# A change to a kernel

A Trainium2 kernel in raw Bass. Each change is traced through the code before it is run; then its result is given, and at the end why.

## The inputs

From the reference program:

~~~python
kernel_name = 'mk_gnn_preln_d4_gnn_r64_153d70'
~~~

The reference program's inputs, by name, type and shape:

~~~text
x: float32 [50000, 128]
src: int32 [12500]
dst: int32 [12500]
edge_attr_128: float32 [12500, 128]
edge_weight: float32 [12500]
L0_gnn_W1: float32 [128, 128]
L0_gnn_b1: float32 [128]
L0_gnn_W2: float32 [128, 128]
L0_gnn_b2: float32 [128]
L0_gnn_W3: float32 [128, 128]
L0_gnn_b3: float32 [128]
L0_gnn_Wl: float32 [128, 128]
L0_gnn_bl: float32 [128]
L1_gnn_eps: float32 [1]
L1_gnn_W1: float32 [128, 256]
L1_gnn_b1: float32 [256]
L1_gnn_gamma1: float32 [256]
L1_gnn_beta1: float32 [256]
L1_gnn_W2: float32 [256, 128]
L1_gnn_b2: float32 [128]
L1_gnn_gamma2: float32 [128]
L1_gnn_beta2: float32 [128]
L2_gnn_W_h_weight: float32 [128, 128]
L2_gnn_W_h_bias: float32 [128]
L3_gnn_W1: float32 [128, 128]
L3_gnn_b1: float32 [128]
L3_gnn_W2: float32 [128, 128]
L3_gnn_b2: float32 [128]
~~~

## The kernel

This version passes the check below. Parts that the changes do not touch are left out, as marked.

~~~python
import concourse.bass as bass
from concourse import mybir
from contextlib import ExitStack
import collections
import itertools
import numpy as np
F32 = mybir.dt.float32
BF16 = mybir.dt.bfloat16
I32 = mybir.dt.int32
ALU = mybir.AluOpType
AF = mybir.ActivationFunctionType
P = 128
D = 128
N = 50000
E = 12500
NT = -(-E // P)
EP = NT * P
SUB = (4, 3)
IT = NT // sum(SUB)
GR = 4 * P
DG = -(-N // GR)
DR = DG * GR
TAILP = (N - (DG - 1) * GR) // 4
RG = -(-EP // GR)
RR = RG * GR
GROUPS = DG + 2 * RG
# ... lines 27 to 33 left out
def build(nc, x, src, dst, attr, ew, W01, b01, W02, b02, W03, b03, W0l, b0l, eps1, W11, b11, ga1, be1,
# ... lines 35 to 37 left out
    def sem(name):
        s = nc.alloc_semaphore(name=name)
        scopes[-1].append(s)
        return s
# ... lines 42 to 48 left out
    def sems(name, n):
        return [sem(f"{name}{i}") for i in range(n)]
    def after(eng, s, value):
        if not (isinstance(value, int) and value <= 0):
            eng.wait_ge(s, value)
    passed = sem("passed")
# ... lines 55 to 58 left out
    def sb(ctx, name, shape, dt=F32):
        return ctx.enter_context(nc.sbuf_tensor(name, shape, dt))
    def ps(ctx, name):
        return ctx.enter_context(nc.psum_tensor(name, [P, 512], F32))
    def dram(name, shape, dt=F32):
        return nc.dram_tensor(name, shape, dt, kind="Internal").ap()
    def column(v):
# ... lines 66 to 71 stand in the diff
        return i * sum(SUB) + b * SUB[0]
    node_tab = dram("node_tab", (N, 2))
    xd_tab = dram("xd_tab", (EP, D))
# ... lines 75 to 80 left out
    hin_tab = dram("hin_tab", (GROUPS * GR, D))
    y2_tab = dram("y2_tab", (GROUPS, P, 512))
# ... lines 83 to 85 left out
    ident = sb(top, "ident", [P, P])
# ... lines 87 to 91 left out
    w11 = sb(top, "w11", [P, 2 * D])
    w12 = sb(top, "w12", [P, 2, D])
# ... lines 94 to 116 left out
    maskd = sb(top, "maskd", [P, DG, 4])
    gram = sb(top, "gram", [P, 130])
    bn1 = sb(top, "bn1", [P, 4])
    bn2 = sb(top, "bn2", [P, 2])
    G = [sb(top, f"h_G{b}", [P, 4, D]) for b in range(2)]
    M = [sb(top, f"h_M{b}", [P, 4, D]) for b in range(2)]
    T = [sb(top, f"h_T{b}", [P, 4 * P]) for b in range(2)]
    Z = [sb(top, f"h_Z{b}", [P, 4, D]) for b in range(2)]
    PH = [ps(top, f"h_P{b}") for b in range(2)]
# ... lines 126 to 130 left out
    class Norm:
        def __init__(self, ctx, tag, widths, on_act=None):
# ... lines 133 to 181 left out
        def act_apply(self, act, j, b, rows, normed):
            act.wait_ge(self.shifted, j + 1)
            for k in range(self.widths(j)[b]):
                c = 4 * b + k
                last = nc.scalar.activation(normed[:, k, :], rows[:, k, :], AF.Relu, scale=self.rs[:, c:c + 1],
                                            bias=self.nm[:, c:c + 1])
            last.then_inc(self.normed, 1)
    def peeled(eng, n, body):
        body(0)
        with eng.Fori(1, n) as i:
            body(i)
# ... lines 193 to 198 left out
    class Hop:
# ... lines 200 to 217 left out
        def dve_messages(self, dve, i, b, features=None, features_in=None, own=None):
# ... lines 219 to 222 left out
            if self.kind == "own":
                weights, ends = own
# ... lines 225 to 239 left out
        def pe_turn(self, pe, i, b):
            n, use, t, nt = self.at(i, b)
            rows = M
            if self.kind == "walk":
                rows = G
# ... lines 245 to 283 left out
    PAIRS = DG // 2
    PG_S = 2 * D
    pg = ExitStack()
    PG = ps(pg, "PG")
    zeros3 = sb(pg, "zeros3", [3, P], BF16)
    ctx = phase()
# ... lines 290 to 293 left out
    chain, slots = [], []
# ... lines 295 to 305 left out
    GAP = {}
    for hop in hops[1:]:
        GAP[hop.h] = len(slots)
# ... lines 309 to 312 left out
    NS = len(chain)
# ... lines 314 to 319 left out
    def is_e(s):
        return chain[s] == "E"
    def width(s):
        return SUB if is_e(s) else (4, 4)
    def number(s):
        return chain[:s].count(chain[s])
    def e_before(s):
        return chain[:s].count("E")
    def d_before(s):
        return chain[:s].count("D")
    def x_need(s, b):
# ... lines 331 to 341 stand in the diff
    b3col = sb(ctx, "b3col", [P, 1])
    b3bc = sb(ctx, "b3bc", [P, P])
# ... lines 344 to 350 left out
    free_t = sb(ctx, "free_t", [NT, P], BF16)
# ... lines 352 to 357 left out
    io_a, io_b = sb(ctx, "io_a", [P, P], BF16), sb(ctx, "io_b", [P, 4 * DG], BF16)
    OH = 4
    oh_a = [sb(ctx, f"oh_a{k}", [P, P], BF16) for k in range(OH)]
    oh_b = [sb(ctx, f"oh_b{k}", [P, 4 * DG], BF16) for k in range(OH)]
    valid = sb(ctx, "valid", [P, 4])
    PN = ps(ctx, "n_P")
    two = lambda n, shape: [sb(ctx, f"a_{n}{b}", shape) for b in range(2)]
    X = [two(f"XR{k}_", [P, 4, D]) for k in range(RING)]
# ... lines 366 to 371 stand in the diff
    fill = XDW[0][:, :, :, :].rearrange("p b t d -> p (b t d)")[0:DG, :].rearrange("p (n c) -> p n c", c=2)
    sp_f, sp_r = (XDW[1][0:1, b, :, :] for b in range(2))
    HR, MH, FE = SN[0], R1, R2
    PA, P3 = [ps(ctx, f"a_PA{b}") for b in range(2)], [ps(ctx, f"a_P3{b}") for b in range(2)]
    ln1 = Norm(ctx, "a_ln1", lambda s: width(s), on_act="all")
    ln2 = Norm(ctx, "a_ln2", lambda s: width(s), on_act="all")
    sn, mn = Norm(ctx, "s_ln", SUB, on_act="all"), Norm(ctx, "m_ln", SUB, on_act="all")
    cleared, edges_in, filled, tab_init, weights_in, zeroed = (sem(n) for n in (
        "cleared", "edges_in", "filled", "tab_init", "weights_in", "zeroed"))
    consts_set, ident_set, iota_set, zeros3_set, ones_set = (sem(n) for n in (
        "consts_set", "ident_set", "iota_set", "zeros3_set", "ones_set"))
    src_cast, ids_cast, flags_set, runs_set, ends_got, carry_set, sums_set = (sem(n) for n in (
        "src_cast", "ids_cast", "flags_set", "runs_set", "ends_got", "carry_set", "sums_set"))
    src_turned, ids_turned, ends_turned, carry_turned, sums_turned = (sem(n) for n in (
        "src_turned", "ids_turned", "ends_turned", "carry_turned", "sums_turned"))
    src_set, deg_set, deg_root, own_set, params_set = (sem(n) for n in (
        "src_set", "deg_set", "deg_root", "own_set", "params_set"))
    keep_st, keep_ld = sem("keep_st"), sem("keep_ld")
    w_turned, w_copied, b3_set, w_prod, w3l_set, parts_set, split_in, split_late = (sem(n) for n in (
        "w_turned", "w_copied", "b3_set", "w_prod", "w3l_set", "parts_set", "split_in", "split_late"))
    dve_own, oh_set, oh_used = (sem(n) for n in ("dve_own", "oh_set", "oh_used"))
    slots_set, slot_got, row_set = sem("slots_set"), sems("slot_got", 4), sem("row_set")
    free_set, free_turned, free_out, free_st = sem("free_set"), sem("free_turned"), sem("free_out"), sem("free_st")
# ... lines 395 to 401 stand in the diff
    xd_got, xd_st, xd_ld, wd_set, m_x1_st, m_h_st, m_v = ([sems(f"xd_got{k}", 2) for k in range(2)], [sems(f"xd_st{k}", 2) for k in range(2)], sems("xd_ld", 4),
                                                                 sem("wd_set"), sems("m_x1_st", 4), sems("m_h_st", 2),
                                                                 sem("m_v"))
    feat_in, feat_pad, mh_st, mh_ones = sems("feat_in", 2), sem("feat_pad"), sems("mh_st", 2), sem("mh_ones")
# ... lines 406 to 408 left out
    padded = [(t, base) for t in (hin_tab, x1_tab) for base in (E0, S0)]
    padded += [(t, base) for t in msg_tab[1:] + step_tab + [last_tab] for base in (0, RR)]
    def dense_load(eng, table, g, tile, s):
        if g == DG - 1:
            eng.dma_start(tile[0:TAILP, :, :], table[g * GR:N, :].rearrange("(p j) d -> p j d", j=4)).then_inc(s, 16)
        else:
            eng.dma_start(tile[:, :, :], group_rows(table, g)).then_inc(s, 16)
    with nc.Block() as block:
        @block.sync
        def _(sp):
# ... lines 419 to 423 left out
            sp.dma_start(ef["ef_w"][0:FULL, :], ew[0:FULL * P].rearrange("(t p) -> t p", p=P)).then_inc(edges_in, 16)
            sp.dma_start(ed["ed_p"][0:1, 1:P], dst[0:P - 1].rearrange("(o p) -> o p", o=1)).then_inc(edges_in, 16)
            sp.wait_ge(filled, 1)
            sp.dma_start(node_tab[0:DG * 508, :].rearrange("(p c) o -> p c o", p=DG), fill[:, 0:508, :]).then_inc(tab_init, 16)
            sp.dma_start(node_tab[DG * 508:N, :].rearrange("(p c) o -> p c o", p=1), fill[0:1, 0:N - DG * 508, :]).then_inc(tab_init, 16)
            sp.wait_ge(flags_set, 1)
            sp.dma_start(keep_d.rearrange("o (t p) -> (o t) p", p=P), ef["ef_keep"][:, :]).then_inc(keep_st, 16)
            sp.wait_ge(parts_set, 1)
            for k, part in enumerate((sp_h, sp_m, sp_l)):
# ... lines 433 to 445 stand in the diff
                    dense_load(sp, x, 2 * number(s) + b, X[s % RING][b], x_in[s % RING][b])
            def e_rows(s, table, rows, ready, done):
                i = number(s)
                for b, nt in enumerate(SUB):
                    sp.wait_ge(ready, 2 * i + b + 1)
                    sp.dma_start(edge_rows(table, 0, first_tile(i, b), nt), rows[b][:, 0:nt, 0:D]).then_inc(done[b], 16)
            def step(s):
                if s:
                    for b in range(2):
                        hin_store(s - 1, b)
                if is_e(s):
                    e_rows(s, msg_tab[1], R1, r1_set, r1_st)
                for b in range(2):
                    sp.wait_ge(x1, 2 * s + b + 1)
                    x_load(s + RING, b)
                    if is_e(s):
                        i, nt = number(s), SUB[b]
                        sp.dma_start(edge_rows(x1_tab, E0, first_tile(i, b), nt), X1[b][:, 0:nt, :]).then_inc(x1_st[b], 16)
                    else:
                        sp.dma_start(group_rows(x1_tab, 2 * number(s) + b), X1[b][:, :, :]).then_inc(x1_st[b], 16)
                if is_e(s):
                    e_rows(s, msg_tab[2], R2, r2_set, r2_st)
            def xd_load(i):
                for b, nt in enumerate(SUB):
                    u = i % 2
                    if i < 2:
                        sp.wait_ge(sn.normed, 2 * (IT - 2 + i) + b + 1)
# ... lines 473 to 490 left out
            def m_store(i):
                for b, nt in enumerate(SUB):
                    sp.wait_ge(mn.normed, 2 * i + b + 1)
# ... lines 494 to 498 left out
            def it_stores(hop, i):
# ... lines 500 to 503 left out
                for b in range(2):
                    n, use, t, nt = hop.at(i, b)
                    if hop.h < 2:
                        sp.wait_ge(h_out, n + 1)
                        sp.dma_start(edge_rows(hop.store, RR, t, nt), RS[:, t:t + nt, :]).then_inc(h_st[b], 16)
# ... lines 509 to 511 left out
                    else:
                        sp.wait_ge(h_z, n + 1)
                        sp.dma_start(edge_rows(hin_tab, S0, t, nt), MH[b][:, 0:nt, 0:D]).then_inc(mh_st[b], 16)
# ... lines 515 to 524 left out
            for k, sl in enumerate(slots):
                for t, base in itertools.islice(tails, 2 if k > 2 else 0):
                    sp.dma_start(t[base + EP:base + RR, :].rearrange("(p j) d -> p j d", p=P), zrow[:, :, :]).then_inc(zeroed, 16)
                if sl.its:
                    for rows, part, which in itertools.islice(late_rows, 6):
                        sp.dma_start(rows, part[0:1, which, :]).then_inc(split_late, 16)
                if sl.its and sl.its[0] == (hops[0], 0):
                    raw_store(0)
                if k == GAP[2] + 1:
                    xd_load(0)
# ... lines 535 to 540 stand in the diff
                for hop, i in sl.its[1:]:
                    it_stores(hop, i)
                if k == GAP[1]:
                    sp.wait_ge(free_out, 1)
# ... lines 545 to 558 stand in the diff
        @block.gpsimd
        def _(pool):
# ... lines 561 to 564 left out
            nc.gpsimd.memset(ef["ef_w"][:, :], 0.0).then_inc(cleared, 1)
            nc.gpsimd.memset(ident[:, :], 0.0).then_inc(ident_set, 1)
# ... lines 567 to 574 left out
            nc.gpsimd.memset(valid[:, :], 1.0).then_inc(iota_set, 1)
# ... lines 576 to 591 left out
            for i in range(IT):
                s = E_STEP[i]
                for b, nt in enumerate(SUB):
                    t = first_tile(i, b)
                    after(pool, x1, 2 * (s - RING) + b + 1)
                    for j in range(nt):
                        pool.indirect_dma_start(out=X[s % RING][b][:, j, :], out_offset=None, in_=x[:, :],
                                                in_offset=bass.IndirectOffsetOnAxis(ap=src_i[:, t + j:t + j + 1], axis=0)).then_inc(x_got[s % RING][b], 16)
# ... lines 600 to 641 left out
        def _(pe):
            pe.wait_ge(ident_set, 2)
            pe.wait_ge(src_cast, 1)
            nc.tensor.transpose(PN[:, 0:NT], ef["ef_s"][:, :], ident[0:NT, 0:NT]).then_inc(src_turned, 1)
# ... lines 646 to 656 left out
            nc.tensor.transpose(PH[1][:, 2 * P:2 * P + NT], ef["ef_sw"][:, :], ident[0:NT, 0:NT])
            nc.tensor.transpose(PH[1][:, 3 * P:3 * P + NT], ef["ef_cn"][:, :], ident[0:NT, 0:NT]).then_inc(sums_turned, 1)
            pe.wait_ge(weights_in, 16 * N_LOADS)
            nc.tensor.transpose(P3[0][:, 0:P], w3[:, :], ident[:, :])
            nc.tensor.transpose(P3[0][:, P:2 * P], whs[:, :], ident[:, :]).then_inc(w_turned, 1)
# ... lines 662 to 667 left out
            def turn(s, b):
                pe.wait_ge(ln1.normed, 2 * s + b + 1)
                after(pe, e2, 2 * (s - 1) + b + 1)
                for k in range(width(s)[b]):
                    last = nc.tensor.transpose(PA[b][:, k * P:(k + 1) * P], rows_in(s, b)[:, k, :], ident[:, :])
                last.then_inc(t0, 1)
# ... lines 674 to 679 left out
            def back(s, b, which):
                i, nt = number(s), SUB[b]
                h, ready, turned = ((H1, e1, back1), (H2, e2, back2))[which]
# ... lines 683 to 688 left out
                for k in range(nt):
                    last = nc.tensor.transpose(PH[b][:, k * P:(k + 1) * P], h[b][:, k, :], ident[:, :])
                last.then_inc(turned, 1)
            def rows(s, b):
                nt = width(s)[b]
                pe.wait_ge(e2, 2 * s + b + 1)
                after(pe, x1, 2 * (s - 1) + b + 1)
                nc.tensor.matmul(P3[b][:, 0:nt * P], ones3[:, :], split_x1[:, 0:nt * P], start=True, stop=False)
# ... lines 697 to 709 stand in the diff
                    pe.wait_ge(h_z, n + 1)
                    for k in range(nt):
                        last = nc.tensor.matmul(PG[:, PG_S:PG_S + D + 1], MH[b][:, k, 0:D], MH[b][:, k, 0:D + 1], start=False, stop=False,
                                                skip_group_check=True)
# ... lines 714 to 731 left out
            for k, sl in enumerate(slots):
                s = sl.step
                ahead = HIST[s + 1] if s + 1 < HIST_SLOTS else ()
                for b in range(2):
                    turn(s, b)
                histogram(ahead[0:8])
                for b in range(2):
                    prod(s, b, 0)
# ... lines 740 to 745 stand in the diff
                        pe.wait_ge(mh_ones, 1)
                    hop_turn(hop, i)
# ... lines 748 to 750 left out
                if s == 0:
# ... lines 752 to 754 left out
                    nc.tensor.matmul(PG[:, 0:PG_S + D + 1], zeros3[:, :], split_x1[:, 0:PG_S + D + 1], start=True, stop=False)
                if is_e(s):
                    for b in range(2):
# ... lines 758 to 763 stand in the diff
                    rows(s, b)
                if is_e(s):
# ... lines 766 to 775 stand in the diff
        def _(act):
            loads = [(w3[:, :], W03[:, :]), (wl[:, :], W0l[:, :]), (whs[:, :], Wh[:, :]), (b3col[:, :], column(b03)),
                     (rbl[:, :], b0l.partition_broadcast(P)), (rbh[:, :], bh.partition_broadcast(P)),
                     (w01[:, :], W01[:, :]), (w02[:, :], W02[:, :]),
                     (w31[:, :], W31[:, :]), (w32[:, :], W32[:, :]), (w11[:, :], W11[:, :]),
                     (w12[:, :, :], W12.rearrange("(c p) n -> p c n", p=P)),
# ... lines 782 to 795 left out
            act.dma_start(ef["ef_w"][FULL:NT, 0:REST], ew[FULL * P:E].rearrange("(o p) -> o p", o=1)).then_inc(edges_in, 16)
# ... lines 797 to 803 left out
            nc.scalar.activation(b3bc[:, :], ident[:, :], AF.Identity, bias=b3col[:, :], scale=0.0).then_inc(b3_set, 1)
            act.wait_ge(w_turned, 1)
            nc.scalar.activation(w3t[:, :], P3[0][:, 0:P], AF.Copy)
            nc.scalar.activation(wht[:, :], P3[0][:, P:2 * P], AF.Copy).then_inc(w_copied, 1)
            act.wait_ge(w_prod, 1)
            nc.scalar.activation(w3l[:, :], P3[1][:, 0:P], AF.Copy).then_inc(w3l_set, 1)
# ... lines 810 to 818 left out
            def h0(s, b):
# ... lines 820 to 822 left out
                nc.scalar.activation(H0[b][:, 0:nt, :], PA[b][:, 0:nt * P], AF.Copy).then_inc(e0, 1)
            def h(s, b, which):
# ... lines 825 to 828 left out
                if s and is_e(s - 1):
                    act.wait_ge(back, 2 * number(s - 1) + b + 1)
# ... lines 831 to 838 stand in the diff
                after(act, r1_st[b], 16 * i)
                nc.scalar.activation(R1[b][:, 0:nt, 0:D], PH[b][:, 0:nt * P].rearrange("p (t d) -> p t d", d=D), AF.Copy).then_inc(r1_set, 1)
# ... lines 841 to 850 left out
            def it_rows(hop, i):
                for b in range(2):
# ... lines 853 to 858 left out
                    elif hop.h == 3:
# ... lines 860 to 862 left out
                        for k in range(nt):
                            last = nc.scalar.activation(MH[b][:, k, 0:D], PH[b][:, k * P:(k + 1) * P], AF.Identity,
# ... lines 865 to 868 left out
                ln1_apply(0, b)
            for k, sl in enumerate(slots):
# ... lines 871 to 876 stand in the diff
                    h(s, b, 0)
                if s:
                    hin(s - 1, 0)
                if s + 1 < NS:
# ... lines 881 to 885 left out
                if is_e(s):
                    for b in range(2):
                        r1_rows(s, b)
# ... lines 889 to 894 stand in the diff
                for hop, i in sl.its:
                    if hop.h == 0 and i + 1 < IT:
# ... lines 897 to 903 left out
                        m_apply(i - 1)
                if k == GAP[3]:
# ... lines 906 to 913 stand in the diff
            def step(ins):
                own[0] += 1
                ins.then_inc(dve_own, 1)
                dve.wait_ge(dve_own, own[0])
            dve.wait_ge(edges_in, 16 * 11)
            nc.vector.tensor_copy(ef["ef_s"][:, :], ed["ed_s"][:, :]).then_inc(src_cast, 1)
            nc.vector.tensor_copy(ef["ef_a"][:, :], ed["ed_a"][:, :])
            nc.vector.tensor_copy(ef["ef_n"][:, :], ed["ed_n"][:, :])
            step(nc.vector.tensor_copy(ef["ef_p"][:, :], ed["ed_p"][:, :]))
            nc.vector.tensor_tensor(ef["ef_keep"][:, :], ef["ef_p"][:, :], ef["ef_a"][:, :], ALU.is_equal)
            nc.vector.tensor_tensor(ef["ef_end"][:, :], ef["ef_n"][:, :], ef["ef_a"][:, :], ALU.not_equal).then_inc(flags_set, 1)
            dve.wait_ge(src_turned, 1)
            nc.vector.tensor_copy(src_i[:, :], PN[:, 0:NT]).then_inc(src_set, 1)
            dve.wait_ge(flags_set, 1)
            dve.wait_ge(consts_set, 1)
            nc.vector.tensor_tensor_scan(runs[:, 0, :], ef["ef_keep"][:, :], ef["ef_w"][:, :], 0.0, ALU.mult, ALU.add)
            nc.vector.tensor_tensor_scan(runs[:, 1, :], ef["ef_keep"][:, :], ef["ef_one"][:, :], 0.0, ALU.mult, ALU.add)
            step(nc.vector.tensor_tensor_scan(runs[:, 2, :], ef["ef_keep"][:, :], ef["ef_zero"][:, :], 1.0, ALU.mult, ALU.add))
            nc.vector.tensor_copy(runs[:, 3, :], runs[:, 2, :]).then_inc(runs_set, 1)
# ... lines 933 to 948 left out
            nc.vector.scalar_tensor_tensor(ef["ef_sw"][:, :], runs[:, 2, :], carry[:, 0:1], runs[:, 0, :], ALU.mult, ALU.add)
            nc.vector.scalar_tensor_tensor(ef["ef_cn"][:, :], runs[:, 2, :], carry[:, 1:2], runs[:, 1, :], ALU.mult, ALU.add).then_inc(sums_set, 1)
# ... lines 951 to 976 left out
            def stats1(s):
                for b, nt in enumerate(width(s)):
                    dve.wait_ge((x_got if is_e(s) else x_in)[s % RING][b], x_need(s, b))
# ... lines 980 to 1000 left out
                    nc.vector.tensor_scalar(oh_a[t % OH][:, :], io_a[:, :], a_f[:, t:t + 1], None, ALU.is_equal)
                    nc.vector.tensor_scalar(oh_b[t % OH][:, :], io_b[:, :], b_f[:, t:t + 1], None, ALU.is_equal).then_inc(oh_set, 1)
# ... lines 1003 to 1009 stand in the diff
                else:
                    j = number(s)
                    ln2.dve_rstd(dve, s, mask=maskd[:, 2 * j:2 * j + 2, :].rearrange("p o j -> p (o j)"), masked=j)
            def x1_rows(s):
                for b, nt in enumerate(width(s)):
                    dve.wait_ge(m3, 2 * s + b + 1)
                    after(dve, x1_st[b], 16 * s)
                    after(dve, ln2.normed, 2 * (s - 1) + b + 1)
# ... lines 1018 to 1023 left out
            def r2_rows(s):
                i = number(s)
                for b, nt in enumerate(SUB):
                    dve.wait_ge(back2, 2 * i + b + 1)
                    after(dve, r2_st[b], 16 * i)
                    nc.vector.tensor_copy(R2[b][:, 0:nt, :], PH[b][:, 0:nt * P].rearrange("p (t d) -> p t d", d=D)).then_inc(r2_set, 1)
# ... lines 1030 to 1036 left out
            def messages(hop, i, b):
# ... lines 1038 to 1044 left out
                if hop.h == 0:
                    dve.wait_ge(sn.normed, 2 * i + b + 1)
# ... lines 1047 to 1081 left out
            for k, sl in enumerate(slots):
                s = sl.step
                first, second = (sl.its + (None, None))[:2]
# ... lines 1085 to 1125 left out
                            hop.dve_affine(dve, i, b)
                    if hop.h == 2:
                        x1_ends(hop, i)
# ... lines 1129 to 1134 stand in the diff
                for hop, i in sl.its[1:]:
                    if hop.h == 2:
                        m_moments(i - 1)
# ... lines 1138 to 1141 left out
                        m_rstd(i - 1)
                    if hop.h < 3:
                        for b in range(2):
# ... lines 1145 to 1153 stand in the diff
    end(ctx)
    ctx = phase()
    q1 = sb(ctx, "b_q1", [P, 2 * D])
    gram2 = sb(ctx, "b_gram2", [P, PG_S + D + 1])
    w11e = sb(ctx, "b_w11e", [P, 2 * D])
    onec = sb(ctx, "b_onec", [P, 1])
    c2 = [sb(ctx, f"b_c{k}", [P, 2]) for k in range(8)]
    rec = sb(ctx, "b_rec", [P, GROUPS, 6])
# ... lines 1162 to 1164 left out
    g_cp, g_pe, g_dve, g_pool = sem("g_cp"), sem("g_pe"), sem("g_dve"), sem("g_pool")
    bn_own, bn2_own = sem("bn_own"), sem("bn2_own")
    pool_pow = sem("pool_pow")
    PB1 = ps(ctx, "b_P1")
    with nc.Block() as block:
        @block.scalar
        def _(act):
            nc.scalar.activation(gram2[:, :], PG[:, 0:PG_S + D + 1], AF.Copy, scale=1.0 / N).then_inc(g_cp, 1)
        @block.gpsimd
        def _(pool):
# ... lines 1175 to 1178 left out
        def _(pe):
            pe.wait_ge(g_cp, 2)
            pe.wait_ge(g_pool, 1)
            nc.tensor.matmul(PB1[:, 0:2 * D], gram[:, 0:D], w11[:, :], start=True, stop=True).then_inc(g_pe, 1)
# ... lines 1183 to 1192 left out
        def _(dve):
            own = [0]
            def step(ins):
                own[0] += 1
                ins.then_inc(bn_own, 1)
                dve.wait_ge(bn_own, own[0])
# ... lines 1199 to 1205 left out
            nc.vector.tensor_tensor(q1[:, :], w11[:, :], PB1[:, 0:2 * D], ALU.mult).then_inc(g_dve, 1)
# ... lines 1207 to 1212 left out
            step(nc.vector.tensor_tensor(bn1[:, 0:2], c2[2][:, :], col[:, C_GA1:C_GA1 + 2], ALU.mult))
            step(nc.vector.tensor_tensor(c2[3][:, :], c2[0][:, :], col[:, C_B11:C_B11 + 2], ALU.add))
            step(nc.vector.tensor_tensor(c2[3][:, :], col[:, C_B11:C_B11 + 2], c2[3][:, :], ALU.subtract))
            step(nc.vector.tensor_tensor(c2[4][:, :], c2[3][:, :], bn1[:, 0:2], ALU.mult))
            step(nc.vector.tensor_tensor(bn1[:, 2:4], c2[4][:, :], col[:, C_BE1:C_BE1 + 2], ALU.add))
            nc.vector.tensor_scalar(c2[5][:, :], bn1[:, 2:4], 0.0, None, ALU.max).then_inc(g_dve, 1)
            dve.wait_ge(g_pe, 3)
# ... lines 1220 to 1326 stand in the diff
                    after(dve, b_st[b], 16 * j)
# ... lines 1328 to 1335 stand in the diff
        def _(dve):
            own = [0]
            def step(ins):
                own[0] += 1
                ins.then_inc(bn2_own, 1)
                dve.wait_ge(bn2_own, own[0])
            ALLR = float((DG + RG) * GR)
            step(nc.vector.tensor_copy(rec[:, DG:DG + RG, :], rec[:, DG + RG:GROUPS, :]))
# ... lines 1344 to 1360 left out
        def _(pool):
# ... lines 1362 to 1365 left out
    ctx = phase()
    SP_N, EP_N = RG // 2, RG // 2
    MIX, D0 = SP_N, SP_N + EP_N + 1
    NJ = D0 + PAIRS
# ... lines 1370 to 1389 left out
    slots, left = [Slot3(j, ()) for j in range(D0)], collections.deque(range(D0, NJ))
# ... lines 1391 to 1406 left out
    Y, X1, X2, NR = ring("Y"), ring("X1"), ring("X2"), ring("NR")
    HT, O = ([sb(ctx, f"l_{n}{b}", [P, 4, D]) for b in range(2)] for n in ("HT", "O"))
    XB = [[ps(ctx, f"l_XB{r}{b}") for b in range(2)] for r in range(2)]
# ... lines 1410 to 1412 left out
    ln2 = Norm(ctx, "l_ln2", lambda j: (4, 4), on_act="all")
    pn = Norm(ctx, "p_ln", SUB, on_act="all")
    y_in, x1_in = ([sems(f"{n}{r}_", 2) for r in range(2)] for n in ("y_in", "x1_in"))
    z_set, turned, x2_set, x3_sum, turned2, h_set, p1_set, tanh_set, p2_set, o_set, x3_set = (sem(n) for n in (
# ... lines 1417 to 1431 left out
    with nc.Block() as block:
        @block.sync
        def _(sp):
# ... lines 1435 to 1441 left out
            def load_x1(j):
                if j < NJ:
                    for b in range(2):
                        g = group(j, b)
                        after(sp, x2_set, 2 * (j - 2) + b + 1)
                        rows = {"D": lambda: group_rows(x1_tab, g), "E": lambda: group_rows(x1_tab, DG + g),
# ... lines 1448 to 1521 left out
        def _(pool):
# ... lines 1523 to 1558 left out
        def _(pe):
            pc_user = [None, None]
            def turn(j):
                for b in range(2):
                    q = 2 * j + b
                    pe.wait_ge(z_set, q + 1)
                    if j >= 2:
                        if is_d(j - 2):
                            pe.wait_ge(o_set, 2 * (j - 2 - D0) + b + 1)
                        elif full(j - 2, b):
                            pe.wait_ge(normed2[b], no2(j - 2, b) + 1)
                        else:
                            pe.wait_ge(x2_set, q - 3)
                    for k in range(4):
                        last = nc.tensor.transpose(XB[j % 2][b][:, k * P:(k + 1) * P], Y[j % 2][b][:, k, :], ident[:, :])
                    last.then_inc(turned, 1)
# ... lines 1575 to 1597 left out
            def rows(j):
# ... lines 1599 to 1682 left out
        def _(act):
# ... lines 1684 to 1699 left out
            def norm2(j):
                j2 = j - MIX
                act.wait_ge(ln2.shifted, j2 + 1)
                for b in range(2):
# ... lines 1704 to 1708 left out
                    for k in range(4):
                        c = 4 * b + k
                        rows = X2[j % 2][b][:, k, :] if is_d(j) else XB[j % 2][b][:, k * D:(k + 1) * D]
                        if full(j, b):
                            last = nc.scalar.activation(to[:, k, :], rows, AF.Relu, scale=ln2.rs[:, c:c + 1],
                                                        bias=ln2.nm[:, c:c + 1])
# ... lines 1715 to 1784 left out
        def _(dve):
# ... lines 1786 to 1804 left out
            def stats2(j):
# ... lines 1806 to 1813 left out
                for b in range(2):
                    if is_d(j):
                        dve.wait_ge(x3_set, 2 * (j - D0) + b + 1)
                    for k in range(4):
                        rows = X2[j % 2][b][:, k, :] if is_d(j) else XB[j % 2][b if full(j, b) else 0][:, k * D:(k + 1) * D]
# ... lines 1819 to 1856 left out
            def affine(i, b):
                n, t, nt = hop_at(i, b)
                scale, bias = (inv_cnt, rbh) if i < F0 else (dinvu, rb31)
# ... lines 1860 to 1868 left out
            def update(i):
                for b in range(2):
                    n, t, nt = hop_at(i, b)
                    dve.wait_ge(wk_z, n + 1)
                    nc.vector.scalar_tensor_tensor(RS[:, t:t + nt, :], Z[b][:, 0:nt, :], 0.0, RS[:, t:t + nt, :], ALU.max, ALU.add).then_inc(wk_out, 1)
# ... lines 1874 to 1962 left out
~~~

## The check

Each version is built for the chip and then run in the instruction-level simulator with its race detector on. The run must end, and the outputs must be finite and agree with the reference within bounds. A version can fail by a data race, a semaphore race, a deadlock, NaN or inf, wrong values, a read of memory that it has not written, or a refusal by the build. The simulator fills memory that was never written with NaN and refuses most reads of bytes that still belong to an earlier tile.

## Change 1, to the kernel above

~~~diff
--- before.py
+++ after.py
@@ -66,6 +66,8 @@
         return v.rearrange("(p o) -> p o", o=1)
     def group_rows(table, g):
         return table[bass.ds(g * GR, GR), :].rearrange("(p j) d -> p j d", j=4)
+    def turned_group(g):
+        return hin_tab[g * GR:(g + 1) * GR, :].rearrange("(p j) d -> p (j d)", j=4)
     def edge_rows(table, base, tile, nt):
         return table[bass.ds(tile * P + base, nt * P), :].rearrange("(t p) d -> p t d", p=P)
     def first_tile(i, b):
@@ -331,11 +333,12 @@
         used = [r for r in range(s % RING, s + 1, RING) if is_e(r) == is_e(s)]
         return len(used) * 16 * (SUB[b] if is_e(s) else 1)
     def hin_need(s):
-        return 16 * (2 * e_before(s) + d_before(s))
+        return 16 * 2 * e_before(s)
     ed = {n: sb(ctx, n, [NT, P], I32) for n in ("ed_a", "ed_n", "ed_p", "ed_s")}
-    ef = {n: sb(ctx, n, [NT, P]) for n in ("ef_a", "ef_n", "ef_p", "ef_s", "ef_w", "ef_end", "ef_keep", "ef_sw", "ef_cn",
-                                           "ef_one", "ef_zero")}
-    runs = sb(ctx, "runs", [NT, 4, P])
+    ef = {n: sb(ctx, n, [NT, P]) for n in ("ef_w", "ef_end", "ef_keep", "ef_sw", "ef_cn", "ef_one", "ef_zero")}
+    runs_w, ef_w4 = sb(ctx, "runs", [P, 4, P]), sb(ctx, "ef_4", [P, 4, P])
+    runs = runs_w[0:NT, :, :]
+    ef.update({n: ef_w4[0:NT, k, :] for k, n in enumerate(("ef_a", "ef_n", "ef_p", "ef_s"))})
     ends2, carry2 = sb(ctx, "ends2", [2, 2, NT]), sb(ctx, "carry2", [2, NT + 2])
     carry = sb(ctx, "carry", [NT, 2])
     w3t, w3, wl, whs = (sb(ctx, n, [P, D]) for n in ("w3t", "w3", "wl", "whs"))
@@ -366,6 +369,7 @@
     NR, H0, H1, H2, X1 = (two(n, [P, 4, D]) for n in ("NR", "H0", "H1", "H2", "X1"))
     HI, R1 = two("HI", [P, 4, 130]), two("R1", [P, 4, 130])
     R2 = two("R2", [P, 4, D])
+    HC = [t[:, :, :].rearrange("p k d -> p (k d)") for t in (runs_w, ef_w4)]
     XDW = [sb(ctx, f"a_XD{k}", [P, 2, 4, D]) for k in range(2)]
     XD = [[w[:, b, :, :] for b in range(2)] for w in XDW]
     SN = [two(f"SN{k}", [P, 4, D]) for k in range(2)]
@@ -395,7 +399,8 @@
     x_in, x_got = [sems(f"x_in{k}", 2) for k in range(RING)], [sems(f"x_got{k}", 2) for k in range(RING)]
     t0, e0, m1, e1, m2, e2, m3, x1 = (sem(n) for n in ("rows_turned", "h0_set", "prod1", "h1_set", "prod2", "h2_set", "prod3",
                                                        "x1_set"))
-    gr = sem("gram_added")
+    mask_set = sem("mask_set")
+    d_turn, d_copy, hd_st = sem("d_turn"), sem("d_copy"), sems("hd_st", 2)
     x1_st, hin_st = sems("x1_st", 2), sems("hin_st", 2)
     back1, back2, r1_set, r2_set, r1_st, r2_st = (sem("h1_back"), sem("h2_back"), sem("r1_set"), sem("r2_set"), sems("r1_st", 2),
                                                   sems("r2_st", 2))
@@ -433,13 +438,16 @@
                 for r in range(4):
                     sp.dma_start(split_x1[k:k + 1, r * D:(r + 1) * D], part[0:1, 0, :]).then_inc(split_in, 16)
             def hin_store(s, b):
-                sp.wait_ge(ln2.normed, 2 * s + b + 1)
                 if is_e(s):
+                    sp.wait_ge(ln2.normed, 2 * s + b + 1)
                     i, nt = number(s), SUB[b]
                     for table, base in ((msg_tab[3], 0), (hin_tab, E0)):
                         sp.dma_start(edge_rows(table, base, first_tile(i, b), nt), HI[b][:, 0:nt, 0:D]).then_inc(hin_st[b], 16)
-                else:
-                    sp.dma_start(group_rows(hin_tab, 2 * number(s) + b), HI[b][:, :, 0:D]).then_inc(hin_st[b], 16)
+            def dense_store(s, b):
+                if not is_e(s):
+                    q = 2 * number(s) + b
+                    sp.wait_ge(d_copy, q + 1)
+                    sp.dma_start(turned_group(q), HC[b]).then_inc(hd_st[b], 16)
             def x_load(s, b):
                 if s < NS and not is_e(s):
                     after(sp, x1, 2 * (s - RING) + b + 1)
@@ -535,6 +543,9 @@
                     xd_load(1)
                 if k == GAP[3] + 1:
                     features(0)
+                if sl.step > 1:
+                    for b in range(2):
+                        dense_store(sl.step - 2, b)
                 for hop, i in sl.its[:1]:
                     it_stores(hop, i)
                 step(sl.step)
@@ -545,14 +556,16 @@
                     sp.dma_start(free_d.rearrange("o (t p) -> (o t) p", p=P), free_t[:, :]).then_inc(free_st, 16)
                 if k == GAP[3]:
                     m_store(IT - 1)
-            for b in range(2):
-                hin_store(NS - 1, b)
+            for s in (NS - 2, NS - 1):
+                for b in range(2):
+                    dense_store(s, b)
             sp.wait_ge(zeroed, 16 * len(padded))
             sp.wait_ge(split_late, 16 * 3 * (8 + STEPS - 1))
             sp.wait_ge(free_st, 16)
             for b in range(2):
                 sp.wait_ge(x1_st[b], 16 * NS)
                 sp.wait_ge(hin_st[b], hin_need(NS))
+                sp.wait_ge(hd_st[b], 16 * PAIRS)
                 sp.wait_ge(m_x1_st[b], 16 * (IT // 2))
                 sp.wait_ge(m_x1_st[2 + b], 16 * (IT // 2))
                 sp.wait_ge(mh_st[b], 16 * IT)
@@ -697,13 +710,18 @@
                 for k in range(nt):
                     last = nc.tensor.matmul(P3[b][:, k * P:(k + 1) * P], H2[b][:, k, :], w3l[:, :], start=False, stop=(k == nt - 1))
                 last.then_inc(m3, 1)
-            def gram_dense(s):
-                for b in range(2):
-                    pe.wait_ge(ln2.normed, 2 * s + b + 1)
-                    for k in range(4):
-                        last = nc.tensor.matmul(PG[:, 0:D + 1], HI[b][:, k, 0:D], HI[b][:, k, 0:D + 1], start=False, stop=False,
-                                                skip_group_check=True)
-                    last.then_inc(gr, 1)
+            def gram_dense(s, b):
+                pe.wait_ge(ln2.normed, 2 * s + b + 1)
+                for k in range(4):
+                    nc.tensor.matmul(PG[:, 0:D + 1], HI[b][:, k, 0:D], HI[b][:, k, 0:D + 1], start=False, stop=False,
+                                     skip_group_check=True)
+                q = 2 * number(s) + b
+                pe.wait_ge(*((d_copy, q) if q else (mask_set, 1)))
+                if s >= slots[GAP[1]].step - 1:
+                    pe.wait_ge(free_out, 1)
+                for k in range(4):
+                    last = nc.tensor.transpose(PN[:, k * P:(k + 1) * P], HI[b][:, k, 0:D], ident[:, :])
+                last.then_inc(d_turn, 1)
             def gram_mean(i):
                 for b, nt in enumerate(SUB):
                     n = mean.at(i, b)[0]
@@ -740,6 +758,7 @@
                 histogram(ahead[8:16])
                 if k == GAP[1]:
                     pe.wait_ge(free_set, 1)
+                    pe.wait_ge(d_copy, 2 * d_before(s - 1))
                     nc.tensor.transpose(PN[0:NT, 0:P], free[:, :], ident[:, :]).then_inc(free_turned, 1)
                 for hop, i in sl.its[:1]:
                     if hop.h == 3 and i == 0:
@@ -758,6 +777,8 @@
                         back(s, b, 0)
                 for hop, i in sl.its[:1]:
                     hop_prod(hop, i)
+                if s and not is_e(s - 1):
+                    gram_dense(s - 1, 0)
                 for hop, i in sl.its[1:]:
                     hop_turn(hop, i)
                 for b in range(2):
@@ -766,10 +787,11 @@
                     for b in range(2):
                         back(s, b, 1)
                 if s and not is_e(s - 1):
-                    gram_dense(s - 1)
+                    gram_dense(s - 1, 1)
                 for hop, i in sl.its[1:]:
                     hop_prod(hop, i)
-            gram_dense(NS - 1)
+            for b in range(2):
+                gram_dense(NS - 1, b)
             gram_mean(IT - 1)
             nc.tensor.matmul(PG[:, 0:PG_S + D + 1], zeros3[:, :], split_x1[:, 0:PG_S + D + 1], start=False, stop=True)
         @block.scalar
@@ -831,8 +853,13 @@
                 nc.scalar.activation(dst_h[b][:, 0:nt, :], PA[b][:, 0:nt * P], AF.Relu, bias=col[:, c:c + 1]).then_inc(done, 1)
             def hin(s, b):
                 after(act, hin_st[b], hin_need(s))
-                after(act, gr, 2 * d_before(s) - 1 + b)
+                after(act, d_turn, 2 * d_before(s) - 1 + b)
                 ln2.act_apply(act, s, b, X1[b], HI[b][:, :, 0:D])
+            def hin_turned(s, b):
+                q = 2 * number(s) + b
+                act.wait_ge(d_turn, q + 1)
+                after(act, hd_st[b], 16 * number(s))
+                nc.scalar.activation(HC[b], PN[:, :], AF.Copy).then_inc(d_copy, 1)
             def r1_rows(s, b):
                 i, nt = number(s), SUB[b]
                 act.wait_ge(back1, 2 * i + b + 1)
@@ -871,6 +898,8 @@
                 s = sl.step
                 for b in range(2):
                     h0(s, b)
+                if s > 1 and not is_e(s - 2):
+                    hin_turned(s - 2, 1)
                 if s:
                     ln2.act_std(act, s - 1)
                 for b in range(2):
@@ -889,6 +918,8 @@
                 if s + 1 < NS:
                     for b in range(2):
                         ln1_apply(s + 1, b)
+                if s and not is_e(s - 1):
+                    hin_turned(s - 1, 0)
                 if k + 1 < len(slots) and slots[k + 1].its and slots[k + 1].its[0] == (hops[0], 0):
                     sn.act_std(act, 0)
                     s_apply(0)
@@ -906,8 +937,11 @@
                     mn.act_std(act, IT - 1)
                     m_apply(IT - 1)
             ln2.act_std(act, NS - 1)
+            hin_turned(NS - 2, 1)
             for b in range(2):
                 hin(NS - 1, b)
+            for b in range(2):
+                hin_turned(NS - 1, b)
         @block.vector
         def _(dve):
             own = [0]
@@ -1003,7 +1037,8 @@
             def mask():
                 dve.wait_ge(oh_used, NT)
                 step(nc.vector.tensor_scalar(maskd[:, :, :], PN[:, 0:4 * DG].rearrange("p (g j) -> p g j", j=4), 0.0, None, ALU.is_equal))
-                step(nc.vector.tensor_tensor(maskd[:, DG - 1, :], maskd[:, DG - 1, :], valid[:, :], ALU.mult))
+                nc.vector.tensor_tensor(maskd[:, DG - 1, :], maskd[:, DG - 1, :], valid[:, :], ALU.mult).then_inc(mask_set, 1)
+                dve.wait_ge(mask_set, 1)
             def rstd2(s):
                 if is_e(s):
                     ln2.dve_rstd(dve, s)
@@ -1129,6 +1164,9 @@
                 if second:
                     for b in range(2):
                         messages(*second, b)
+                if k == GAP[1]:
+                    dve.wait_ge(free_turned, 1)
+                    nc.vector.tensor_copy(free_t[:, :], PN[0:NT, 0:P]).then_inc(free_out, 1)
                 x1_rows(s)
                 if is_e(s):
                     r2_rows(s)
@@ -1145,9 +1183,6 @@
                             hop.dve_affine(dve, i, b)
                     if hop.h == 2:
                         x1_ends(hop, i)
-                if k == GAP[1]:
-                    dve.wait_ge(free_turned, 1)
-                    nc.vector.tensor_copy(free_t[:, :], PN[0:NT, 0:P]).then_inc(free_out, 1)
                 if k == GAP[3]:
                     m_scaled(IT - 1)
             rstd2(NS - 1)
@@ -1220,107 +1255,98 @@
             step(nc.vector.tensor_tensor(y0[:, :], PB1[:, 4:5], col[:, C_B12:C_B12 + 1], ALU.add))
     ctx2 = phase()
     HI = [sb(ctx2, f"b_HI{b}", [P, 4, D]) for b in range(2)]
-    HT = [sb(ctx2, f"b_HT{b}", [P, 512]) for b in range(2)]
-    ZT = [[sb(ctx2, f"b_Z{c}{b}", [P, 512]) for b in range(2)] for c in range(2)]
+    HT = [[sb(ctx2, f"b_HT{r}{b}", [P, 512]) for b in range(2)] for r in range(2)]
+    ZT = [[[sb(ctx2, f"b_Z{r}{c}{b}", [P, 512]) for b in range(2)] for c in range(2)] for r in range(2)]
     Y = [sb(ctx2, f"b_Y{b}", [P, 512]) for b in range(2)]
     BP = [ps(ctx2, f"b_BP{b}") for b in range(2)]
-    BQ = [ps(ctx2, f"b_BQ{b}") for b in range(2)]
+    BQ = [[ps(ctx2, f"b_BQ{b}") for b in range(2)], [PG, PB1]]
+    BT = PH
     b_in, b_turn, b_ht, b_p1, b_z, b_p2, b_y, b_rec, b_st = (sems("b_in", 2), sem("b_turn"), sem("b_ht"), sems("b_p1_", 2),
                                                             sems("b_z_", 2), sem("b_p2"), sem("b_y"), sem("b_rec"), sems("b_st", 2))
-    BPAIRS = GROUPS // 2
-    BT, BQ2 = PH, [PG, PB1]
+    t_in = [sems(f"t_in{r}_", 2) for r in range(2)]
+    BPAIRS, BD = GROUPS // 2, DG // 2
+    def b_ready(j, b):
+        return (t_in[j % 2][b], 16 * (j // 2 + 1)) if j < BD else (b_ht, 2 * (j - BD) + b + 1)
     with nc.Block() as block:
         @block.sync
         def _(sp):
-            def load(j, ends=(False, False)):
-                for b in range(2):
-                    after(sp, b_turn, 2 * j + b - 1)
-                    if ends[b]:
-                        rows = hin_tab[bass.ds((2 * j + b) * GR, GR), :].rearrange("(k p) d -> p k d", p=P)
-                    else:
-                        rows = group_rows(hin_tab, 2 * j + b)
-                    sp.dma_start(HI[b][:, :, :], rows).then_inc(b_in[b], 16)
+            def load(j):
+                for b in range(2):
+                    g = 2 * j + b
+                    if j < BD:
+                        after(sp, b_p1[1], 2 * (j - 2) + b + 1)
+                        sp.dma_start(HT[j % 2][b][:, :], turned_group(g)).then_inc(t_in[j % 2][b], 16)
+                    elif j < BPAIRS:
+                        after(sp, b_turn, 2 * (j - BD - 1) + b + 1)
+                        if g >= DG + RG:
+                            rows = hin_tab[g * GR:(g + 1) * GR, :].rearrange("(k p) d -> p k d", p=P)
+                        else:
+                            rows = group_rows(hin_tab, g)
+                        sp.dma_start(HI[b][:, :, :], rows).then_inc(b_in[b], 16)
             def store(j):
                 for b in range(2):
                     sp.wait_ge(b_y, 2 * j + b + 1)
-                    sp.dma_start(y2_tab[bass.ds(2 * j + b, 1), :, :].rearrange("o p r -> p (o r)"), Y[b][:, :]).then_inc(b_st[b], 16)
+                    sp.dma_start(y2_tab[2 * j + b:2 * j + b + 1, :, :].rearrange("o p r -> p (o r)"), Y[b][:, :]).then_inc(b_st[b], 16)
             load(0)
             load(1)
-            FIRST = (DG + RG) // 2
-            with sp.Fori(0, FIRST - 2) as j:
+            for j in range(BPAIRS):
                 load(j + 2)
                 store(j)
-            load(FIRST, (False, True))
-            store(FIRST - 2)
-            with sp.Fori(FIRST - 1, BPAIRS - 2) as j:
-                load(j + 2, (True, True))
-                store(j)
-            store(BPAIRS - 2)
-            store(BPAIRS - 1)
             for b in range(2):
                 sp.wait_ge(b_st[b], 16 * BPAIRS)
         @block.tensor
         def _(pe):
             def turn(j):
-                for b in range(2):
-                    q = 2 * j + b
-                    pe.wait_ge(b_in[b], 16 * (j + 1))
-                    after(pe, b_ht, q - 1)
-                    for k in range(4):
-                        last = nc.tensor.transpose(BT[b][:, k * P:(k + 1) * P], HI[b][:, k, :], ident[:, :])
-                    last.then_inc(b_turn, 1)
-            def it(j, w1, more=True):
+                if BD <= j < BPAIRS:
+                    for b in range(2):
+                        q = 2 * (j - BD) + b
+                        pe.wait_ge(b_in[b], 16 * (j - BD + 1))
+                        after(pe, b_ht, q - 1)
+                        for k in range(4):
+                            last = nc.tensor.transpose(BT[b][:, k * P:(k + 1) * P], HI[b][:, k, :], ident[:, :])
+                        last.then_inc(b_turn, 1)
+            def first(j):
                 for c in range(2):
                     for b in range(2):
                         q = 2 * j + b
-                        pe.wait_ge(b_ht, q + 1)
+                        w1 = w11 if q >= DG + RG else w11e
+                        pe.wait_ge(*b_ready(j, b))
                         after(pe, b_z[c], q - 1)
-                        nc.tensor.matmul((BQ, BQ2)[c][b][:, :], w1[b][:, c * D:(c + 1) * D], HT[b][:, :], start=True, stop=True).then_inc(b_p1[c], 1)
-                if more:
-                    turn(j + 1)
+                        nc.tensor.matmul(BQ[c][b][:, :], w1[:, c * D:(c + 1) * D], HT[j % 2][b][:, :], start=True, stop=True).then_inc(b_p1[c], 1)
+            def second(j):
                 for b in range(2):
                     q = 2 * j + b
                     after(pe, b_y, q - 1)
                     for c in range(2):
                         pe.wait_ge(b_z[c], q + 1)
-                        last = nc.tensor.matmul(BP[b][:, :], w12[:, c, :], ZT[c][b][:, :], start=(c == 0), stop=(c == 1))
+                        last = nc.tensor.matmul(BP[b][:, :], w12[:, c, :], ZT[j % 2][c][b][:, :], start=(c == 0), stop=(c == 1))
                     last.then_inc(b_p2, 1)
-            FIRST_S = DG + RG
-            assert FIRST_S % 2
-            turn(0)
-            it(0, (w11e, w11e))
-            with pe.Fori(1, FIRST_S // 2) as j:
-                it(j, (w11e, w11e))
-            it(FIRST_S // 2, (w11e, w11))
-            with pe.Fori(FIRST_S // 2 + 1, BPAIRS - 1) as j:
-                it(j, (w11, w11))
-            it(BPAIRS - 1, (w11, w11), more=False)
+            for j in range(BPAIRS):
+                first(j)
+                turn(j + 1)
+                if j:
+                    second(j - 1)
+            second(BPAIRS - 1)
         @block.scalar
         def _(act):
             def turned(j):
-                for b in range(2):
-                    q = 2 * j + b
-                    act.wait_ge(b_turn, q + 1)
-                    after(act, b_p1[1], q - 1)
-                    nc.scalar.activation(HT[b][:, :], BT[b][:, :], AF.Copy).then_inc(b_ht, 1)
-            def it(j, more=True):
+                if BD <= j < BPAIRS:
+                    for b in range(2):
+                        act.wait_ge(b_turn, 2 * (j - BD) + b + 1)
+                        act.wait_ge(b_p1[1], 2 * (j - 2) + b + 1)
+                        nc.scalar.activation(HT[j % 2][b][:, :], BT[b][:, :], AF.Copy).then_inc(b_ht, 1)
+            for j in range(BPAIRS):
                 for c in range(2):
                     for b in range(2):
                         q = 2 * j + b
                         act.wait_ge(b_p1[c], q + 1)
-                        after(act, b_p2, q - 1)
-                        nc.scalar.activation(ZT[c][b][:, :], (BQ, BQ2)[c][b][:, :], AF.Relu, bias=bn1[:, 2 + c:3 + c],
+                        after(act, b_p2, q - 3)
+                        nc.scalar.activation(ZT[j % 2][c][b][:, :], BQ[c][b][:, :], AF.Relu, bias=bn1[:, 2 + c:3 + c],
                                              scale=bn1[:, c:c + 1]).then_inc(b_z[c], 1)
-                if more:
-                    turned(j + 1)
-            turned(0)
-            it(0)
-            with act.Fori(1, BPAIRS - 1) as j:
-                it(j)
-            it(BPAIRS - 1, more=False)
+                turned(j + 1)
         @block.vector
         def _(dve):
-            def it(j):
+            for j in range(BPAIRS):
                 for b in range(2):
                     q = 2 * j + b
                     dve.wait_ge(b_p2, q + 1)
@@ -1328,8 +1354,7 @@
                     after(dve, b_rec, q - 1)
                     nc.vector.tensor_scalar(Y[b][:, :], BP[b][:, :], col[:, C_B12:C_B12 + 1], None, ALU.add).then_inc(b_y, 1)
                     dve.wait_ge(b_y, q + 1)
-                    nc.vector.bn_stats(rec[:, bass.ds(q, 1), :].rearrange("p o s -> p (o s)"), Y[b][:, :]).then_inc(b_rec, 1)
-            peeled(dve, BPAIRS, it)
+                    nc.vector.bn_stats(rec[:, q, :], Y[b][:, :]).then_inc(b_rec, 1)
     end(ctx2)
     with nc.Block() as block:
         @block.vector
~~~

### Trace

1. Diff, in order.
 - `turned_group(g)`: a [128, 512] view of 512 rows of `hin_tab`.
 - `hin_need` drops its D term. `runs` and `ef_a/n/p/s` become `[0:NT]` views of `runs_w` and `ef_w4`, both [P,4,P]. `HC` names the same two tensors.
 - `gr` goes; `mask_set`, `d_turn`, `d_copy`, `hd_st` come.
 - SP: D steps stored by `dense_store` two slots later from `HC`.
 - PE: `gram_dense(s, b)` also transposes `HI[b]` into `PN`, with new waits around the `free` transpose.
 - ACT: `hin_turned` copies `PN` to `HC[b]`.
 - DVE: `mask_set` on the second mask op; the `free_t` copy moves ahead of `x1_rows`.
 - Phase b: `HT` and `ZT` doubled, dense groups loaded already turned, `Fori` loops unrolled, `second(j-1)` issued after `first(j)`.

2. Constants. NT=98, DG=98, RG=25, GROUPS=148, PAIRS=49, BPAIRS=74, BD=49, IT=14. `DG + RG` = 123.

3. Do `HC` writes hit bytes still in use by `runs` or `ef_a..ef_s`? The first `hin_turned` (q=0) waits `d_turn` 1. The PE raises that after `pe.wait_ge(mask_set, 1)`, and DVE raises `mask_set` after its scans, casts and `step` waits. PE reads such as the `ef_s` transpose stand earlier in the PE queue. The Trainium skill has MATMULs complete in program order and DVE as strict FIFO. Readers on printed lines are ordered. Names are unchanged and the views keep NT partitions. Space is equal: 2048 bytes for `runs` and 4×512 for the four rows.

4. `PN` is one 2 KiB bank, 512 fp32. Who else uses it? The `ef_s` and `carry2` transposes at the start, then the histogram (392 columns), then `mask`, then `free` at `GAP[1]`.
 - q=0 waits `mask_set`, raised after the `step` on the op that reads `PN`.
 - q≥1 waits `d_copy` ≥ q, so the previous copy has left the bank. Copies run in q order: at slot s `hin_turned(s-2,1)`, then `hin_turned(s-1,0)`.
 - `free`: slot step s waits `d_copy` ≥ `2*d_before(s-1)`, every D through s-2. The b=1 copy of s-2 is on ACT right after `h0(s)`, whose `turn(s)` is already issued.
 - Then `gram_dense(s-1, 0)` meets `s >= slots[GAP[1]].step - 1` and waits `free_out`.
 Four transposes fill all 512 columns before the copy. PE write, ACT read and DVE read of the bank never overlap.

5. Does the `free_out` wait close a cycle? `gram_dense(s-1,0)` precedes `rows(s,b)`, and DVE's `x1_rows(s)` waits `m3` from `rows`. With the copy after `x1_rows` this would be a cycle; the diff puts it before. DVE needs only `free_turned`, issued earlier on PE. `messages(*second)` stands in front, but the printed lines show nothing in it that needs a PE instruction behind `gram_dense(s-1,0)`.

6. Reuse of `HI`. `hin(s,b)` waits `d_turn` ≥ `2*d_before(s)-1+b`. With 3 earlier D's: 5 for b=0 and 6 for b=1, exactly the last D's transposes, which follow its gram matmuls. After an E, `hin_st[b]` ≥ 32·`e_before`, matching two DMAs per half. With no earlier D, the values -1 and 0 are skipped by `after`. `hin_need(NS)` = 448 = 14·32. Hidden waits on `hin_st` in the pool block are not printed.

7. `HC` reuse. `hin_turned` for D number n waits `hd_st[b]` ≥ 16n; n=0 skips. `dense_store` waits `d_copy` ≥ q+1. Final: `hd_st[b]` ≥ 16·49, one per D. Only one store per semaphore can be in flight, so its count has no second meaning.

8. ACT/SP/PE cycle? At slot s ACT's `hin_turned(s-1,0)` needs the store of a D ≤ s-2, issued at the head of SP slot s. SP reaches it after `step(s-1)` and the second hop's stores of slot s-1, whose producers stand in slot s-1. `gram_dense(s-1,0)` on PE sits before `hop_turn` of the second hop and needs `hin(s-1,0)` and `d_copy` of the previous D, both earlier on ACT. `gram_dense(s-1,1)` needs `hin_turned(s-1,0)`, which follows `ln1_apply(s+1)` and does not need DVE's later half of slot s. No ring appears in the printed order.

9. Tail. ACT: `hin_turned(NS-2,1)`, `hin(NS-1,0)`, `hin(NS-1,1)` with `d_turn` ≥ 96, which `gram_dense(NS-2,1)` gives; then copies q=96 and 97. PE's b=1 waits `d_copy` 97, supplied after q=96. SP stores NS-2 then NS-1, satisfying `hd_st` 16·48. `hin_turned(NS-2,1)` has no `is_e` guard, so it assumes D at NS-2. The chain lines are left out; `gram_dense(NS-1)` already assumes D last, and 49 of 63 steps are D.

10. Layout. `HC[d, k*128+p]` holds feature d of row 4p+k. The old phase b built that matrix with `group_rows` plus a transpose. `turned_group` puts and gets partition d as 512 contiguous values, same view both ways, so values agree. Each group is written once and read once in printed code.

11. Phase b loads. j=0,1 skip. j=2 waits `b_p1[1]` ≥ 1 and 2: the c=1 matmuls of j=0, following c=0 in PE order. j=48 uses `t_in[0]` ≥ 400 = 25 loads. j=49: `HI` first use, waits -1 and 0; ACT copies to `HT[1]` after `b_p1[1]` ≥ 95 and 96, the readers of j=47. j=50 waits `b_turn` 1 and 2. Group 122 keeps `group_rows` and `w11e`; group 123 switches to `(k p)` and `w11`, as `load(FIRST, (False, True))` did.

12. Phase b compute. `BQ[c][b]`: `b_z[c]` ≥ q-1. `ZT[j%2]`: `b_p2` ≥ q-3, the second matmul of j-2. `BP[b]`: `b_y` ≥ q-1. `BT[b]`: `b_ht` ≥ q-1, local q. PE order is `first(j)`, `turn(j+1)`, `second(j-1)`. ACT at j needs `second(j-2)`, issued in PE trip j-1, and of ACT's work `turn(j)` there needs only trip j-2. SP issues `load(j+2)` before `store(j)`, and its wait is met by `first(j)` or `turn(j+1)`, both in PE trip j. Last trip: `second(73)` follows the loop and `store(73)` is met. No cycle.

13. Space in phase b grows 12 KiB with the phase-a tiles gone; the total cannot be formed. Banks: `PH` 2, `PG`, `PB1`, `BP` 2, `BQ` 2, eight as before. Operands: ACT reads PSUM and writes fp32 SBUF, DMA touches SBUF and DRAM only.

14. Weighing. Nothing printed fails. The riskiest new access is ACT's read of `PN` against PE's next transposes and the `free` use; `pe.wait_ge(*((d_copy, q) if q else (mask_set, 1)))` with the `d_copy` wait before the `free` transpose and the `free_out` wait closes it. What remains rests on unprinted chain order and pool waits. The forecast is a pass.

Verdict before the run: it passes the check (chance of passing: 83 in 100).

### Result

The version passed the check. It also gave the right result on a Trainium2 chip.

## Why change 1 passed

A near version deadlocked:

~~~text
DeadlockException: Deadlock detected!
simulate(): machine quiescent with 14 timeline(s) still parked — deadlock:
  Core 0: ACT waits for SP, SP waits for ACT.
  Core 0: ACT is stuck at I-10065 (Activation, kernel.py:862): hd_st0 (Sem216) is 112 and must be >= 128. SP I-490 (DMACopy, kernel.py:450) would add 16, but comes 2 instructions after I-486, where SP is stuck; 41 more instructions would add to it.
  Core 0: SP is stuck at I-486 (DMACopy, kernel.py:519): h_out (Sem108) is 2 and must be >= 3. ACT I-10073 (Activation, kernel.py:884) would add 1, but comes 6 instructions after I-10065, where ACT is stuck; 109 more instructions would add to it.
[cut]
~~~

From that version to this one:

~~~diff
--- before.py
+++ after.py
@@ -462,7 +462,4 @@
                     for b in range(2):
                         hin_store(s - 1, b)
-                if s > 1:
-                    for b in range(2):
-                        dense_store(s - 2, b)
                 if is_e(s):
                     e_rows(s, msg_tab[1], R1, r1_set, r1_st)
@@ -547,4 +544,7 @@
                 if k == GAP[3] + 1:
                     features(0)
+                if sl.step > 1:
+                    for b in range(2):
+                        dense_store(sl.step - 2, b)
                 for hop, i in sl.its[:1]:
                     it_stores(hop, i)
@@ -778,8 +778,8 @@
                 for hop, i in sl.its[:1]:
                     hop_prod(hop, i)
+                if s and not is_e(s - 1):
+                    gram_dense(s - 1, 0)
                 for hop, i in sl.its[1:]:
                     hop_turn(hop, i)
-                if s and not is_e(s - 1):
-                    gram_dense(s - 1, 0)
                 for b in range(2):
                     rows(s, b)
@@ -1165,4 +1165,7 @@
                     for b in range(2):
                         messages(*second, b)
+                if k == GAP[1]:
+                    dve.wait_ge(free_turned, 1)
+                    nc.vector.tensor_copy(free_t[:, :], PN[0:NT, 0:P]).then_inc(free_out, 1)
                 x1_rows(s)
                 if is_e(s):
@@ -1181,7 +1184,4 @@
                     if hop.h == 2:
                         x1_ends(hop, i)
-                if k == GAP[1]:
-                    dve.wait_ge(free_turned, 1)
-                    nc.vector.tensor_copy(free_t[:, :], PN[0:NT, 0:P]).then_inc(free_out, 1)
                 if k == GAP[3]:
                     m_scaled(IT - 1)
~~~

It could most easily have broken in a ring between SP and ACT over the turned dense store.

In a slot with step `s`, ACT's `hin_turned(s - 1, 0)` waits `after(act, hd_st[b], 16 * number(s))`. When `s - 2` is dense, that needs the store of `s - 2`, which SP issues in the same slot. The change calls `dense_store(sl.step - 2, b)` before `it_stores` of the first hop, so this store does not wait for rows that ACT makes behind `hin_turned`.

The near version called it inside `step(s)`, after those stores. Its message shows both halves. ACT sits with `hd_st0` at 112, seven stores, and needs 128. The eighth, I-490, comes 2 instructions after SP's I-486. I-486 waits for `h_out` 3, which ACT I-10073 would raise, 6 instructions after the stuck I-10065. Moving the call removes the SP half of the ring.

The rule comes from the code and the message: a producer must not stand on its queue behind a wait that its own consumer's queue serves later.

The moved `free_t` copy removes another likely ring: `gram_dense` waits `free_out` before `rows`, and `x1_rows` waits `m3` from `rows`. The near message does not reach it; not run.

The trace in hindsight. Step 8 decided it. It places the needed store "at the head of SP slot s", after the work of slot s-1, and finds no ring; it passes over the calls that can stand before it in slot s (`raw_store(0)`, `xd_load`, `features(0)`), which the pass shows harmless; that is the pair the near version deadlocked on. Step 5 also rules out the `free_out` cycle by the copy's place before `x1_rows`.

Recounted: 448, 16·49, 400, 95 and 96, group 123, eight banks.

Left-out lines carried part of step 5 (`messages`), step 6 (Pool waits), step 8 (producers of the second hop's stores) and step 9 (dense step at NS-2). The pass settles these for the simulator, and the stated chip result was right too. Step 14 named `PN` as the riskiest access, while the near run broke in the ring of step 8.

To carry over. When a change makes one engine wait for a store's completion before reusing a buffer, check on the storing queue which waits stand before that store in the same slot, and whether the waiting engine serves any of them only later.
